# A change to a kernel

A Trainium2 kernel in raw Bass. Each change is traced through the code before it is run; then its result is given, and at the end why.

## The inputs

From the reference program:

~~~python
kernel_name = 'mk_metaformer_d4_conv_nchw256_r2_1d916c'
~~~

The reference program's inputs, by name, type and shape:

~~~text
x: float32 [8, 128, 32, 32]
L0_conv_w_off: float32 [27, 128, 3, 3]
L0_conv_b_off: float32 [27]
L0_conv_w_conv: float32 [128, 1152]
L0_ffn_gate_w: float32 [128, 8]
L0_ffn_gate_b: float32 [8]
L0_ffn_W1: float32 [8, 128, 256]
L0_ffn_b1: float32 [8, 256]
L0_ffn_W2: float32 [8, 256, 128]
L0_ffn_b2: float32 [8, 128]
L1_conv_weight: float32 [128, 128, 3, 3]
L1_conv_bias: float32 [128]
L1_ffn_W_gat: float32 [128, 16]
L1_ffn_att_src: float32 [4, 4]
L1_ffn_att_dst: float32 [4, 4]
L1_ffn_b_gat: float32 [16]
L1_ffn_ln_gamma: float32 [16]
L1_ffn_ln_beta: float32 [16]
L1_ffn_W1: float32 [4, 128, 256]
L1_ffn_b1: float32 [4, 256]
L1_ffn_W2: float32 [4, 256, 128]
L1_ffn_b2: float32 [4, 128]
L1_ffn_edge_index: int32 [2, 524288]
L2_conv_W_in: float32 [128, 512]
L2_conv_conv_w: float32 [256, 1, 4]
L2_conv_conv_b: float32 [256]
L2_conv_W_x: float32 [256, 40]
L2_conv_W_dt: float32 [8, 256]
L2_conv_b_dt: float32 [256]
L2_conv_A_log: float32 [256, 16]
L2_conv_D: float32 [256]
L2_conv_W_out: float32 [256, 128]
L2_ffn_router_w: float32 [8, 128]
L2_ffn_w1: float32 [8, 128, 128]
L2_ffn_b1: float32 [8, 128]
L2_ffn_w2: float32 [8, 128, 128]
L2_ffn_b2: float32 [8, 128]
L3_conv_W: float32 [128, 128, 3, 3]
L3_ffn_gate_w: float32 [128, 8]
L3_ffn_gate_b: float32 [8]
L3_ffn_w1: float32 [8, 128, 512]
L3_ffn_b1: float32 [8, 512]
L3_ffn_w2: float32 [8, 512, 128]
L3_ffn_b2: float32 [8, 128]
~~~

## The kernel

This version passes the check below. Parts that the changes do not touch are left out, as marked.

~~~python
from contextlib import ExitStack
import numpy as np
import concourse.bass as bass
from concourse import mybir
FP32 = mybir.dt.float32
I32 = mybir.dt.int32
U32 = mybir.dt.uint32
BF16 = mybir.dt.bfloat16
ALU = mybir.AluOpType
ACT = mybir.ActivationFunctionType
AX = mybir.AxisListType
P = 128
IMAGES, SIDE = 8, 32
POS = SIDE * SIDE
TOKENS = IMAGES * POS
BLK = 512
BLOCKS = TOKENS // BLK
TILES = TOKENS // P
# ... lines 19 to 22 left out
    def __init__(self, eng, sem, base=0, apart=False):
        self.eng, self.sem, self.base, self.n, self.apart = eng, sem, base, 0, apart
# ... lines 25 to 30 left out
class Core:
    def __init__(self, nc, a, ctx):
# ... lines 33 to 35 left out
        self.ident = ctx.enter_context(nc.sbuf_tensor("identity", [P, P], FP32))
# ... lines 37 to 39 left out
        self.pair = [ctx.enter_context(nc.psum_tensor(f"banks{i}", [P, 2 * BLK], FP32)) for i in range(4)]
        self.bank = [self.pair[i // 2][:, (i % 2) * BLK:(i % 2 + 1) * BLK] for i in range(8)]
    def sem(self, name):
        self.sems.append(self.nc.alloc_semaphore(name=name))
        return self.sems[-1]
# ... lines 45 to 74 left out
def layernorm(K, tag, eps, padded):
    nc = K.nc
    sem = lambda name: K.sem(f"{tag}_{name}")
# ... lines 78 to 87 left out
    def grid(t):
        return t.rearrange("p (y x) -> p y x", x=SIDE) if padded else t
    with ExitStack() as ctx:
        sq = [ctx.enter_context(nc.sbuf_tensor(f"{tag}_sq{h}", [P, BLK], FP32)) for h in range(TURN)]
        row = ctx.enter_context(nc.sbuf_tensor(f"{tag}_row", [1, TOKENS], FP32))
        deal = ctx.enter_context(nc.sbuf_tensor(f"{tag}_deal", [P, TILES + 1], FP32))
        mean, var, scale = K.bank[0:4], K.bank[4:8], K.bank[0:4]
        with nc.Block() as block:
# ... lines 96 to 116 left out
            def _(act):
                act.preload_act_table_set("sqrt_and_others")
                with act.Fori(0, BLOCKS // TURN) as i:
# ... lines 120 to 122 left out
                    for h in range(TURN):
                        act.wait_ge(var_ready, i * TURN + h + 1)
                        act.activation(row[:, columns(i, h)], var[h][0:1, :], ACT.Copy).then_inc(row_ready, 1)
# ... lines 126 to 129 left out
            def _(dve):
# ... lines 131 to 135 left out
                with dve.Fori(0, BLOCKS // TURN) as i:
                    for h in range(TURN):
                        dve.wait_ge(mean_ready, i * TURN + h + 1)
                        dve.tensor_tensor(view(i, h), grid(K.x[:, columns(i, h)]), grid(mean[h][:, :]), ALU.subtract).then_inc(centred, 1)
                dve.wait_ge(rooted, 1)
                dve.reciprocal(deal[:, 0:TILES], deal[:, 0:TILES]).then_inc(inverted, 1)
                with dve.Fori(0, BLOCKS // TURN) as i:
                    for h in range(TURN):
                        dve.wait_ge(spread, i * TURN + h + 1)
                        dve.tensor_tensor(view(i, h), view(i, h), grid(scale[h][:, :]), ALU.mult).then_inc(normed, 1)
# ... lines 146 to 149 left out
        last = pe.matmul(out, weights[:, t, :], rhs, start=(t == 0), stop=(t == TAPS - 1))
    return last
def conv_residual(K, tag, weight, bias=None):
# ... lines 153 to 156 left out
    with ExitStack() as ctx:
# ... lines 158 to 161 left out
        with nc.Block() as block:
# ... lines 163 to 180 left out
            def _(dve):
# ... lines 182 to 185 left out
                else:
# ... lines 187 to 203 left out
                    dve.tensor_scalar(flat, flat, s[:, 5:6], s[:, 4:5], ALU.subtract, ALU.mult).then_inc(w_ready, 1)
# ... lines 205 to 210 left out
MASK_ROWS, DY_ROWS, DX_ROWS, OFF_ROWS = 0, 32, 64, 96
CHUNKS = POS // P
def deformable(K, tag):
    nc, a = K.nc, K.a
    sem = lambda name: K.sem(f"{tag}_{name}")
    STEPS = 2 * TAPS
    LAG = 2
# ... lines 218 to 224 left out
    coarse_ready, rest_ready, middle_ready, fine_ready, grouped, pick_ready = (
        sem("coarse_ready"), sem("rest_ready"), sem("middle_ready"), sem("fine_ready"), sem("grouped"), sem("pick_ready"))
    b_ready, used, added, chain = sem("b_ready"), sem("used"), sem("added"), sem("chain")
    with ExitStack() as ctx:
        sb = lambda n, shape: ctx.enter_context(nc.sbuf_tensor(f"{tag}_{n}", shape, FP32))
# ... lines 230 to 233 left out
        sb16 = lambda n, shape: ctx.enter_context(nc.sbuf_tensor(f"{tag}_{n}", shape, BF16))
        rest, rows = sb("rest", [OFF_ROWS, POS]), sb16("rows", [3 * 32, 3, POS])
        parts = [sb16(n, [OFF_ROWS, POS]) for n in ("coarse", "middle", "fine")]
        pick = sb16("pick", [3 * 32, 32])
# ... lines 238 to 243 left out
        with nc.Block() as block:
            @block.sync
            def _(sp):
                for to, src in ((w_off, "L0_conv_w_off"), (w_conv, "L0_conv_w_conv")):
                    sp.dma_start(to[:, :, :] if to is w_off else to[:, :], a[src]).then_inc(loaded, 16)
                for to, src in ((b_off, "L0_conv_b_off"), (base, "position_rows"), (neg_qy, "neg_qy"), (neg_qx, "neg_qx")):
                    sp.dma_start(to[:, :], a[src]).then_inc(loaded, 16)
                with sp.Fori(0, IMAGES) as i:
                    sp.wait_ge(fine_ready, i + 1)
                    sp.wait_ge(used, i * STEPS + 3)
                    for q in range(3):
                        for m in range(3):
                            sp.dma_start(rows[32 * m:32 * m + 32, q, :], parts[m][32 * q:32 * q + 32, :]).then_inc(grouped, 16)
# ... lines 257 to 298 left out
            def _(act):
# ... lines 300 to 302 left out
                with act.Fori(0, IMAGES) as i:
# ... lines 304 to 307 left out
                    act.copy(parts[0][:, :], off[:, :]).then_inc(coarse_ready, 1)
                    for k in range(0, ZN, 2):
                        if k == ZN // 4:
                            act.wait_ge(rest_ready, i + 1)
                            act.copy(parts[1][:, :], rest[:, :]).then_inc(middle_ready, 1)
                        c, j = k // ZS, k % ZS
                        act.wait_ge(z_made, i * ZN + k + 1)
                        act.copy(z[:, c, j * ZW:(j + 1) * ZW], z_bank[k % 4][:, 0:ZW]).then_inc(z_copied[0], 1)
# ... lines 316 to 323 left out
            def _(dve):
                dve.wait_ge(loaded, 96)
                dve.sem_inc(added, 2)
                for m in range(3):
                    dve.tensor_copy(pick[32 * m:32 * m + 32, :], K.ident[32 * m:32 * m + 32, 32 * m:32 * m + 32]).then_inc(pick_ready, 1)
# ... lines 329 to 332 left out
                with dve.Fori(0, IMAGES) as i:
# ... lines 334 to 339 left out
                    dve.wait_ge(coarse_ready, i + 1)
                    dve.tensor_tensor(rest[:, :], off[:, :], parts[0][:, :], ALU.subtract).then_inc(rest_ready, 1)
                    dve.wait_ge(middle_ready, i + 1)
                    dve.tensor_tensor(parts[2][:, :], rest[:, :], parts[1][:, :], ALU.subtract).then_inc(fine_ready, 1)
# ... lines 344 to 347 left out
                    for s in range(STEPS):
# ... lines 349 to 356 left out
                        dve.tensor_tensor(hats[s % 3][:, :, :], hats[s % 3][:, :, :], hxm[j][:, :].unsqueeze(1).broadcast_to([P, CHUNKS, BLK]), ALU.mult).then_inc(b_ready, 1)
# ... lines 358 to 367 left out
def moe(K, tag, E, F, kind, names):
# ... lines 369 to 374 left out
    R = 3 * E
    with ExitStack() as ctx:
        sb = lambda n, shape, dt=FP32: ctx.enter_context(nc.sbuf_tensor(f"{tag}_{n}", shape, dt))
# ... lines 378 to 381 left out
        pick32, pick = sb("pick32", [R, E]), sb("pick", [R, E], BF16)
        wload, w2_in, pick_in, pick_ready = s("weights_in"), s("w2_in"), s("pick_in"), s("pick_ready")
        with ExitStack() as inner:
            sc = lambda n, shape: inner.enter_context(nc.sbuf_tensor(f"{tag}_{n}", shape, FP32))
# ... lines 386 to 388 left out
            parts = sc("parts", [P, TILES, 3, E])
            coarse, middle = [inner.enter_context(nc.sbuf_tensor(f"{tag}_{n}", [P, TILES, E], BF16)) for n in ("coarse", "middle")]
# ... lines 391 to 397 left out
            with nc.Block() as block:
                @block.sync
                def _(sp):
                    if kind != "given":
                        sp.dma_start(gw[:, :], gwd).then_inc(loaded, 16)
                    sp.dma_start(idx[:, :, :], a[f"index{E}"]).then_inc(idx_in, 16)
# ... lines 404 to 409 left out
                    sp.dma_start(pick32[:, :], a[f"pick{E}"]).then_inc(pick_in, 16)
# ... lines 411 to 428 left out
                def _(act):
# ... lines 430 to 432 left out
                    for _, dst in turns:
                        for g in range(BLOCKS):
                            act.wait_ge(turned, n + 1)
                            act.copy(dst[:, g * BLK:(g + 1) * BLK], K.bank[1 + n % 2][0:R, :]).then_inc(copied, 1)
                            n += 1
                @block.vector
                def _(dve):
# ... lines 440 to 442 left out
                    if kind == "given":
# ... lines 444 to 449 left out
                        dve.tensor_tensor(tmp[:, :, :], v3(L), wide(m1), ALU.subtract).then_inc(shifted, 1)
# ... lines 451 to 456 left out
                    else:
# ... lines 458 to 464 left out
                        dve.tensor_tensor(tmp[:, :, :], v3(L), wide(m1), ALU.subtract).then_inc(shifted, 1)
# ... lines 466 to 493 left out
                    dve.tensor_tensor(parts[:, :, 2, :], v3(tmp), middle[:, :, :], ALU.subtract).then_inc(gated, 1)
# ... lines 495 to 509 left out
        gate_bank, h_bank, y_bank = [K.bank[0], K.bank[1], K.bank[7]], K.bank[2:5], K.bank[5:7]
        gate_spread, hid_ready, act_done, hid_gated, y_ready, added, ychain = (
            s("gate_spread"), s("hidden_ready"), s("activated"), s("hidden_gated"), s("y_ready"), s("added"), s("ychain"))
        LAG = 2
        with nc.Block() as block:
# ... lines 515 to 518 left out
            def _(pe):
# ... lines 520 to 522 left out
                with pe.Fori(0, IMAGES) as i:
                    for h in range(2):
# ... lines 525 to 527 left out
                        for k in range(STEPS + LAG):
                            if k < STEPS:
# ... lines 530 to 533 left out
                                if k % C == 0:
                                    pe.matmul(gate_bank[e % 3][:, :], pick[:, e:e + 1].broadcast_to([R, P]), g16[:, cols], start=True, stop=True).then_inc(gate_spread, 1)
                            if k >= LAG:
                                j = k - LAG
                                pe.wait_ge(hid_gated, n * STEPS + j + 1)
                                pe.matmul(y_bank[h][:, :], w2[:, j, :], hg[j % 3][:, :], start=(j == 0), stop=False)
                        pe.matmul(y_bank[h][:, :], b2[:, :], gT[:, cols], start=False, stop=True).then_inc(y_ready, 1)
            @block.scalar
            def _(act):
# ... lines 543 to 545 left out
                with act.Fori(0, IMAGES) as i:
# ... lines 547 to 552 left out
            def _(dve):
                dve.sem_inc(added, 2)
                dve.wait_ge(pick_in, 16)
                dve.tensor_copy(pick[:, :], pick32[:, :]).then_inc(pick_ready, 1)
                with dve.Fori(0, IMAGES) as i:
                    for h in range(2):
# ... lines 559 to 565 left out
                        blk = K.x[:, bass.ds(i * POS + h * BLK, BLK)]
                        if kind == "first":
                            link = Link(dve, ychain, n * 7, apart=True)
                            y = y_bank[h][:, :]
# ... lines 570 to 580 left out
                        if kind == "norm2":
                            link = Link(dve, ychain, n)
                            link(dve.tensor_tensor(blk, blk, K.pad[:, bass.ds(i * POS + h * BLK, BLK)], ALU.add))
                        dve.tensor_tensor(blk, blk, y_bank[h][:, :], ALU.add).then_inc(added, 1)
D_INNER, D_STATE, D_CONV, DT_RANK = 256, 16, 4, 8
# ... lines 586 to 593 stand in the diff
        return g
    if d == 1:
        return g[:, :, ::-1]
    return g[:, ::-1, :] if d == 2 else g[:, ::-1, ::-1]
def state_space(K, tag):
    nc, a = K.nc, K.a
    sem = lambda name: K.sem(f"{tag}_{name}")
    EXP_AND_LN = "natural_log_exp_and_others"
    RING, B_SLOTS, C_SLOTS, LAG, POOL_LAG = 8, 4, 2, 3, 4
    POOL_STATES = (1, 4, 6, 9, 11)
    DVE_STATES = tuple(s for s in range(D_STATE) if s not in POOL_STATES)
    ND, NP = len(DVE_STATES), len(POOL_STATES)
    loaded, const_ready, diag_ready, chain = sem("loaded"), sem("const_ready"), sem("diag_ready"), sem("chain_act")
    xm_made, conv_made, rows_made, dt_made, gate_made, out_made = [
# ... lines 608 to 613 stand in the diff
    c_spread, weighted_dve, weighted_pool, summed, y_out = [
        sem(n) for n in ("c_spread", "weighted_dve", "weighted_pool", "summed", "y_out")]
    b_in = [sem(f"b_in{q}") for q in range(B_SLOTS)]
# ... lines 617 to 622 stand in the diff
    def by_pool(g, k):
        return g * (2 * NP) + (k // D_STATE) * NP + POOL_STATES.index(k % D_STATE)
    with ExitStack() as ctx:
        sb = lambda n, shape, dt=FP32: ctx.enter_context(nc.sbuf_tensor(f"{tag}_{n}", shape, dt))
        w_in, w_x, w_dt, w_out = sb("w_in", [P, 2 * D_INNER]), sb("w_x", [P, HALVES, ROWS]), sb("w_dt", [ROWS, D_INNER]), sb("w_out", [P, HALVES, P])
        conv_w, conv_b, b_dt, dd = sb("conv_w", [P, HALVES, D_CONV]), sb("conv_b", [P, HALVES]), sb("b_dt", [P, HALVES]), sb("d", [P, HALVES])
        decay_rate = sb("decay_rate", [P, HALVES, D_STATE])
        conv_diag, d_diag = sb("conv_diag", [P, HALVES, D_CONV, P]), sb("d_diag", [P, HALVES, P])
# ... lines 631 to 637 stand in the diff
        carry = sb("carry", [P, HALVES, D_STATE])
        y, sg = sb("y", [P, HALVES, POS]), sb("sg", [P, HALVES, POS])
        row_store = [nc.dram_tensor(f"{tag}_rows{j}", [2 * D_STATE, POS], FP32).ap() for j in range(2)]
        decay = [K.pair[j][:, :].rearrange("p (h t) -> p h t", h=HALVES) for j in range(2)]
        y_bank, c_bank, bank = K.bank[4:6], K.bank[6], K.bank[7]
        both = lambda t: t[:, :].unsqueeze(1).broadcast_to([P, HALVES, BLK])
        piece = lambda c: slice(c * BLK, (c + 1) * BLK)
        grid = lambda t: t.rearrange("p (y x) -> p y x", x=SIDE)
# ... lines 646 to 659 stand in the diff
                        sp.wait_ge(rows_stored, (g + 1) * 16)
                        for k in range(UNITS):
                            s, c = k % D_STATE, k // D_STATE
                            sp.wait_ge(fed, g * UNITS + k + 1)
                            sp.dma_start(b_all[k % B_SLOTS][:, :], row_store[j][s:s + 1, piece(c)].broadcast_to([P, BLK])).then_inc(b_in[k % B_SLOTS], 16)
                            m = k - POOL_LAG
                            if m >= 0 and m % D_STATE in POOL_STATES:
                                n = by_pool(0, m)
                                sp.wait_ge(weighted_pool, by_pool(g, m) + 1)
                                row = D_STATE + m % D_STATE
                                sp.dma_start(c_all[n % C_SLOTS][:, :], row_store[j][row:row + 1, piece(m // D_STATE)].broadcast_to([P, BLK])).then_inc(c_in[n % C_SLOTS], 16)
# ... lines 671 to 674 left out
                with sp.Fori(1, IMAGES) as i:
                    image(i)
                sp.wait_ge(rows_stored, (IMAGES * DIRECTIONS + 1) * 16)
            @block.gpsimd
            def _(pool):
                pool.memset(xp[:, :, 0:D_CONV - 1], 0.0).then_inc(const_ready, 1)
                pool.sem_inc(fed, B_SLOTS)
                pool.sem_inc(weighted_pool, C_SLOTS)
                def gate_image(i):
                    pool.wait_ge(y_out, (i + 1) * (DIRECTIONS * 2 * HALVES) + 2)
# ... lines 685 to 695 stand in the diff
                                pool.tensor_tensor(dtx[c][:, :, :], dt[j][:, :, piece(c)], xs[j][:, :, piece(c)], ALU.mult).then_inc(dtx_ready, 1)
                                pool.wait_ge(dtx_ready, g * 2 + c + 1)
                            pool.wait_ge(b_in[k % B_SLOTS], g * (UNITS // B_SLOTS * 16) + 16 * (k // B_SLOTS + 1))
                            pool.wait_ge(summed, g * UNITS + k + 1)
                            pool.nop(nofuse=True)
                            pool.tensor_tensor(st[k % RING][:, :, :], dtx[c][:, :, :], both(b_all[k % B_SLOTS]), ALU.mult).then_inc(fed, 1)
                            m = k - POOL_LAG
                            if m >= 0 and m % D_STATE in POOL_STATES:
                                n = by_pool(0, m)
                                pool.wait_ge(c_in[n % C_SLOTS], g * (2 * NP // C_SLOTS * 16) + 16 * (n // C_SLOTS + 1))
                                pool.wait_ge(scanned, (g * UNITS + m + 1 + 2) * HALVES)
                                if m < D_STATE:
                                    pool.wait_ge(carried, g * D_STATE + m + 1)
                                pool.nop(nofuse=True)
                                pool.tensor_tensor(st[m % RING][:, :, :], st[m % RING][:, :, :], both(c_all[n % C_SLOTS]), ALU.mult).then_inc(weighted_pool, 1)
                            if d == 0 and k == GATED_AT and not first:
                                gate_image(i - 1)
                image(0, first=True)
                with pool.Fori(1, IMAGES) as i:
                    image(i)
                gate_image(IMAGES - 1)
# ... lines 717 to 723 stand in the diff
                    h, c = PIECES[n]
                    pe.matmul(bank[:, :], w_in[:, h * P:(h + 1) * P], K.pad[:, bass.ds(image * POS + c * BLK, BLK)], start=True, stop=True).then_inc(xm_made, 1)
                def make_conv(q, n):
                    h, c = PIECES[n]
                    for t in range(D_CONV):
                        last = pe.matmul(bank[:, :], conv_diag[:, h, t, :], xp[:, h, c * BLK + t:c * BLK + t + BLK], start=(t == 0), stop=(t == D_CONV - 1))
                    last.then_inc(conv_made, 1)
                def make_rows(q, j, c):
                    for h in range(HALVES):
                        last = pe.matmul(bank[0:ROWS, :], w_x[:, h, :], xs[j][:, h, piece(c)], start=(h == 0), stop=(h == HALVES - 1))
# ... lines 734 to 740 stand in the diff
                def make_out(c):
# ... lines 742 to 751 stand in the diff
                        pe.wait_ge(weighted_pool, by_pool(g, k) + 1 + C_SLOTS)
# ... lines 753 to 776 stand in the diff
                                    pe.wait_ge(dt_ready, (g + 1) * 4)
                                else:
                                    pe.wait_ge(xm_ready, (g + 1) * 4 + n)
                                make_xm(g + 1, i + (d + 1) // DIRECTIONS, n)
                            if k in CONV_AT:
                                n = CONV_AT.index(k)
# ... lines 783 to 786 left out
                            if k in GATE_AT and d in (1, 2):
                                n = GATE_AT.index(k) + 2 * (d - 1)
# ... lines 789 to 793 left out
                            if k in ROWS_AT:
                                n = ROWS_AT.index(k)
                                if n:
                                    pe.wait_ge(rows_ready, (g + 1) * 2 + n)
# ... lines 798 to 802 left out
                            if k in OUT_AT and d == 0 and not first:
                                n = OUT_AT.index(k)
                                pe.wait_ge(rows_ready, (g + 2) * 2)
# ... lines 806 to 809 left out
                            if k in DT_AT:
                                n = DT_AT.index(k)
                                if n:
                                    pe.wait_ge(dt_ready, (g + 1) * 4 + n)
                                else:
                                    pe.wait_ge(rows_ready, (g + 2) * 2)
# ... lines 816 to 829 left out
                pe.wait_ge(rows_ready, 1)
                make_rows(0, 0, 1)
                pe.wait_ge(rows_ready, 2)
                for n in range(4):
                    if n:
                        pe.wait_ge(dt_ready, n)
                    make_dt(0, 0, n)
                image(0, first=True)
# ... lines 838 to 844 stand in the diff
                pe.wait_ge(out_added, IMAGES * 2 - 1)
                make_out(1)
            @block.scalar
            def _(act):
                act.wait_ge(loaded, 16 * 9)
                act.activation(decay_rate[:, :, :], decay_rate[:, :, :], ACT.Exp).then_inc(chain, 1)
                act.wait_ge(chain, 1)
                act.mul(decay_rate[:, :, :], decay_rate[:, :, :], -1.0).then_inc(chain, 1)
                act.wait_ge(chain, 2)
                for h in range(HALVES):
# ... lines 855 to 861 stand in the diff
                    at = c if d < 2 else 1 - c
                    act.copy(grid(xp[:, h, D_CONV - 1 + at * BLK:D_CONV - 1 + (at + 1) * BLK]), flipped(bank[:, :], d)).then_inc(xm_ready, 1)
                def take_conv(q, j, n):
                    h, c = PIECES[n]
                    act.wait_ge(conv_made, q * 4 + n + 1)
                    act.activation(xs[j][:, h, piece(c)], bank[:, :], ACT.Identity, bias=conv_b[:, h:h + 1]).then_inc(raw_ready, 1)
                def silu_xs(q, j):
                    act.wait_ge(raw_ready, (q + 1) * 4)
                    act.activation(xs[j][:, :, :], xs[j][:, :, :], ACT.Silu).then_inc(xs_ready, 1)
                def silu_gate(i):
                    act.wait_ge(gate_ready, (i + 1) * 4)
                    act.activation(sg[:, :, :], sg[:, :, :], ACT.Silu).then_inc(sg_ready, 1)
                def take_gate(i, n):
                    h, c = PIECES[n]
                    act.wait_ge(gate_made, i * 4 + n + 1)
# ... lines 877 to 883 stand in the diff
                    act.activation(dt[j][:, h, piece(c)], bank[:, :], ACT.Relu, bias=b_dt[:, h:h + 1])
                    act.activation(bank[:, :], bank[:, :], ACT.Abs, bias=b_dt[:, h:h + 1]).then_inc(chain, 1)
                def log_dt(q, n):
                    act.wait_ge(chain, q * 8 + 2 * n + 3)
                    act.activation(bank[:, :], bank[:, :], ACT.Exp, scale=-1.0).then_inc(chain, 1)
                    act.wait_ge(chain, q * 8 + 2 * n + 4)
                    act.activation(bank[:, :], bank[:, :], ACT.Ln, bias=1.0).then_inc(logged, 1)
                def image(i, first=False):
                    for d in range(DIRECTIONS):
                        g, j = i * DIRECTIONS + d, d % 2
                        for k in range(UNITS):
# ... lines 895 to 897 left out
                            for h in range(HALVES):
                                act.wait_ge(scanned, g * UNITS * HALVES + k * HALVES + h + 1)
                                act.activation(decay[k % 2][:, h, :], dt[j][:, h, piece(c)], ACT.Exp, scale=decay_rate[:, h, s:s + 1]).then_inc(decay_ready, 1)
                            if k - 1 in XM_AT:
                                take_xm(g + 1, (d + 1) % DIRECTIONS, XM_AT.index(k - 1))
                            if k - 1 in CONV_AT:
                                take_conv(g + 1, 1 - j, CONV_AT.index(k - 1))
# ... lines 905 to 909 left out
                            if k - 1 in GATE_AT and d in (1, 2):
                                n = GATE_AT.index(k - 1) + 2 * (d - 1)
                                if n == 0 and not first:
                                    act.wait_ge(y_gated, i)
# ... lines 914 to 919 stand in the diff
                                log_dt(g + 1, DT_AT.index(k - 2))
                for n in range(4):
                    take_xm(0, 0, n)
                for n in range(4):
                    take_conv(0, 0, n)
                silu_xs(0, 0)
# ... lines 926 to 931 stand in the diff
                image(0, first=True)
                with act.Fori(1, IMAGES) as i:
                    image(i)
# ... lines 935 to 940 stand in the diff
                def finish_dt(q, j, n):
                    h, c = PIECES[n]
                    dve.wait_ge(logged, q * 4 + n + 1)
# ... lines 944 to 950 stand in the diff
                    dve.wait_ge(scanned, (g * UNITS + k + 1 + 2) * HALVES)
                    dve.wait_ge(c_spread, by_dve(g, k) + 1)
                    if k < D_STATE:
                        dve.wait_ge(carried, g * D_STATE + k + 1)
                    dve.tensor_tensor(st[k % RING][:, :, :], st[k % RING][:, :, :], both(c_bank), ALU.mult).then_inc(weighted_dve, 1)
                def take_y(g, d, c):
                    dve.wait_ge(summed, g * UNITS + c * D_STATE + D_STATE + RING)
                    at = c if d < 2 else 1 - c
# ... lines 959 to 965 stand in the diff
                    dve.wait_ge(out_made, i * 2 + c + 1)
                    blk = K.x[:, bass.ds(i * POS + c * BLK, BLK)]
                    dve.scalar_tensor_tensor(blk, bank[:, :], 1.0 / DIRECTIONS, blk, ALU.mult, ALU.add).then_inc(out_added, 1)
                def image(i, first=False):
                    for d in range(DIRECTIONS):
                        g, j = i * DIRECTIONS + d, d % 2
                        for k in range(UNITS):
                            s, c = k % D_STATE, k // D_STATE
                            dve.wait_ge(fed, g * UNITS + k + 1 + B_SLOTS)
                            if k == D_STATE:
                                dve.wait_ge(carried, (g + 1) * D_STATE - 1)
                            if k == D_STATE + 1:
# ... lines 978 to 986 stand in the diff
                            elif d > 0 or not first:
                                weigh(i * DIRECTIONS + d - 1, UNITS - 1)
                            if k == EVAC_AT + D_STATE:
                                take_y(g, d, 0)
                            if k == EVAC_AT and (d > 0 or not first):
                                take_y(i * DIRECTIONS + d - 1, (d - 1) % DIRECTIONS, 1)
                            if k - 1 in OUT_AT and d == 0 and not first:
                                add_out(i - 1, OUT_AT.index(k - 1))
                            if k - 3 in DT_AT:
                                finish_dt(g + 1, 1 - j, DT_AT.index(k - 3))
# ... lines 997 to 999 left out
                with dve.Fori(1, IMAGES) as i:
                    image(i)
                weigh(IMAGES * DIRECTIONS - 1, UNITS - 1)
                take_y(IMAGES * DIRECTIONS - 1, DIRECTIONS - 1, 1)
                add_out(IMAGES - 1, 0)
                add_out(IMAGES - 1, 1)
# ... lines 1006 to 1030 left out
def compare(dve, src, dst, bit, direction):
    low = 1 << bit
    if direction is None:
        a, b = [t.rearrange("p (m h l) -> p m h l", h=2, l=low) for t in (src, dst)]
# ... lines 1035 to 1041 left out
        last = dve.tensor_tensor(b[:, :, d, :, 1, :], x, z, ALU.min if d else ALU.max)
    return last
def sort_edges(K, tag, keys, tables, zeros):
    nc, a = K.nc, K.a
    sem = lambda name: K.sem(f"{tag}_{name}")
# ... lines 1047 to 1049 left out
    with ExitStack() as ctx:
# ... lines 1051 to 1054 left out
        with nc.Block() as block:
            @block.sync
            def _(sp):
# ... lines 1058 to 1061 left out
                for table in tables:
                    n, width = EDGES // P // ZERO_ROWS, ZERO_ROWS * table.shape[1]
                    sp.dma_start(table.rearrange("(p n e) f -> p n (e f)", p=P, n=n), zeros[:, 0:width].unsqueeze(1).broadcast_to([P, n, width])).then_inc(cleared, 16)
# ... lines 1065 to 1084 left out
            def move(eng, scalar, layout, k, q, dst):
                out, src = dst[:, q * 8 * P:(q + 1) * 8 * P], K.pair[q][:, :]
# ... lines 1087 to 1109 left out
            def _(dve):
# ... lines 1111 to 1126 left out
                for what, layout, bit, direction, k in plan:
                    src, dst = keys[cur][:, :], keys[1 - cur][:, :]
# ... lines 1129 to 1141 left out
def graph_attention(K, tag):
    nc, a = K.nc, K.a
    sem = lambda name: K.sem(f"{tag}_{name}")
# ... lines 1145 to 1148 left out
    with ExitStack() as ctx:
        sb = lambda n, shape, dt=FP32: ctx.enter_context(nc.sbuf_tensor(f"{tag}_{n}", shape, dt))
# ... lines 1151 to 1154 left out
        with ExitStack() as outer:
# ... lines 1156 to 1159 left out
            with ExitStack() as inner:
                keys = [inner.enter_context(nc.sbuf_tensor(f"{tag}_keys{j}", [P, COLS], FP32)) for j in range(2)]
# ... lines 1162 to 1169 left out
        sb = lambda n, shape, dt=FP32: ctx.enter_context(K.nc.sbuf_tensor(f"{tag}_{n}", shape, dt))
        self.src_idx, self.dstf, self.node_rows, self.dst_rows = src_idx, dstf, node_rows, dst_rows
        self.idx = [sb(f"idx{j}", [P, LANE + 1], I32) for j in range(2)]
        self.rows = [sb(f"rows{j}", [P, LANE, HEADS, 1 + EXPERTS1]) for j in range(2)]
# ... lines 1174 to 1189 left out
def count_edges(K, tag, keys, lo, src_idx, dstf, count, first, end, chunks, sources):
    nc, a = K.nc, K.a
    sem = lambda name: K.sem(f"{tag}_{name}")
# ... lines 1193 to 1197 left out
    with ExitStack() as ctx:
        sb = lambda n, shape, dt=FP32: ctx.enter_context(nc.sbuf_tensor(f"{tag}_{n}", shape, dt))
# ... lines 1200 to 1205 left out
        with nc.Block() as block:
# ... lines 1207 to 1217 left out
            def _(pe):
                pe.wait_ge(all_ones, 1)
                pe.matmul(K.bank[1][:, 0:1], ones[:, :], real[:, :], start=True, stop=True).then_inc(counted_real, 1)
# ... lines 1221 to 1233 left out
                pe.matmul(K.bank[3][:, 0:TILES], ones[:, :], count[:, :], start=True, stop=True).then_inc(summed, 1)
            @block.vector
            def _(dve):
# ... lines 1237 to 1264 left out
                with dve.Fori(0, EC) as c:
                    with dve.If(busy > c):
# ... lines 1267 to 1274 left out
                        dve.tensor_tensor(count[:, :], count[:, :], K.bank[0][:, 0:TILES], ALU.add).then_inc(added, 1)
# ... lines 1276 to 1287 left out
def node_tables(K, tag, h, asrc, adst, node_rows, dst_rows):
    nc, a = K.nc, K.a
    sem = lambda name: K.sem(f"{tag}_{name}")
    loaded, made, chain, stored = sem("loaded"), sem("made"), sem("chain"), sem("stored")
    HE = HEADS * EXPERTS1
    with ExitStack() as ctx:
        sb = lambda n, shape, dt=FP32: ctx.enter_context(nc.sbuf_tensor(f"{tag}_{n}", shape, dt))
# ... lines 1295 to 1325 left out
    sem = lambda name: K.sem(f"{tag}_{name}")
# ... lines 1327 to 1343 left out
def edge_pass(K, tag, dstf, dst_at_start, edge_rows, runs, chunks, sources):
    nc = K.nc
    sem = lambda name: K.sem(f"{tag}_{name}")
    W = 1 + EXPERTS1
    rows, begin, rows_in, first_in = sources.rows, sources.begin, sources.rows_in, sources.first_in
    start_in, used, chain = [sem("start_in0"), sem("start_in1")], sem("used"), sem("chain")
    exp_in, exp_out, stored = sem("exp_in"), sem("exp_out"), [sem("stored0"), sem("stored1")]
    with ExitStack() as ctx:
        sb = lambda n, shape, dt=FP32: ctx.enter_context(nc.sbuf_tensor(f"{tag}_{n}", shape, dt))
# ... lines 1353 to 1358 left out
        with nc.Block() as block:
# ... lines 1360 to 1406 left out
            def _(dve):
# ... lines 1408 to 1414 left out
                with dve.Fori(0, EC // 2) as i:
                    for j in range(2):
                        c = i * 2 + j
                        with dve.If(busy > c):
# ... lines 1419 to 1435 left out
                            dve.tensor_tensor(both[:, 0, :, :], both[:, 0, :, :], m[:, :, 1:], ALU.subtract).then_inc(exp_in, 1)
# ... lines 1437 to 1457 left out
def join_runs(K, tag, runs, run_rows):
    nc = K.nc
    sem = lambda name: K.sem(f"{tag}_{name}")
    turned, taken, chain, exp_in, exp_out, back, laid, stored = (
        sem("turned"), sem("taken"), sem("chain"), sem("exp_in"), sem("exp_out"), sem("back"), sem("laid"), sem("stored"))
    with ExitStack() as ctx:
        t = [ctx.enter_context(nc.sbuf_tensor(f"{tag}_{n}", [ROW, RUNS], FP32)) for n in ("top", "sums", "firsts", "lasts")]
        run_top = ctx.enter_context(nc.sbuf_tensor(f"{tag}_run_top", [ROW, RUNS + 1], FP32))
        top, sums, firsts, lasts = t
        GROUPS = EC // 8
        with nc.Block() as block:
            @block.tensor
            def _(pe):
# ... lines 1471 to 1481 left out
                for g in range(2):
                    src = run_top[:, 1:] if g == 0 else lasts[:, :]
# ... lines 1484 to 1526 left out
def node_scores(K, tag, count, first, end, h, asrc, adst, edge_rows, run_rows):
    nc, a = K.nc, K.a
    sem = lambda name: K.sem(f"{tag}_{name}")
    chain, loaded, idx_ready, ends_in, runs_in, exp_in, exp_out, root_in, root_out = [
        sem(n) for n in ("chain", "loaded", "idx_ready", "ends_in", "runs_in", "exp_in", "exp_out", "root_in", "root_out")]
    W, HE = 1 + EXPERTS1, HEADS * EXPERTS1
    with ExitStack() as ctx:
        sb = lambda n, shape, dt=FP32: ctx.enter_context(nc.sbuf_tensor(f"{tag}_{n}", shape, dt))
# ... lines 1535 to 1541 left out
        with nc.Block() as block:
# ... lines 1543 to 1560 left out
            def _(dve):
# ... lines 1562 to 1596 left out
                row = lambda t: t[:, :].unsqueeze(2).broadcast_to([P, TILES, HE])
# ... lines 1598 to 1613 left out
        K = Core(nc, a, ctx)
# ... lines 1615 to 1634 left out
def layouts(v):
# ... lines 1636 to 1643 left out
    for to, src, at in ((DY_ROWS, 0, y), (DX_ROWS, TAPS, x), (MASK_ROWS, 2 * TAPS, 0 * x)):
# ... lines 1645 to 1652 left out
    w_x = v["L2_conv_W_x"]
# ... lines 1654 to 1671 left out
    for e in (4, 8):
        out[f"pick{e}"] = np.tile(np.eye(e, dtype=f32), (3, 1))
# ... lines 1674 to 1685 left out
~~~

## The check

Each version is built for the chip and then run in the instruction-level simulator with its race detector on. The run must end, and the outputs must be finite and agree with the reference within bounds. A version can fail by a data race, a semaphore race, a deadlock, NaN or inf, wrong values, a read of memory that it has not written, or a refusal by the build. The simulator fills memory that was never written with NaN and refuses most reads of bytes that still belong to an earlier tile.

## Change 1, to the kernel above

~~~diff
--- before.py
+++ after.py
@@ -586,8 +586,8 @@
 HALVES = D_INNER // P
 DIRECTIONS = 4
 UNITS = 2 * D_STATE
-ROWS = 2 * D_STATE + DT_RANK
-W_X_AT = 4 * D_STATE
+DT_ROWS = 96
+ROWS = DT_ROWS + DT_RANK
 def flipped(t, d):
     g = t.rearrange("p (y x) -> p y x", x=SIDE)
     if d == 0:
@@ -608,6 +608,7 @@
         sem(n) for n in ("xm_made", "conv_made", "rows_made", "dt_made", "gate_made", "out_made")]
     xm_ready, raw_ready, xs_ready, rows_ready, logged, dt_ready = [
         sem(n) for n in ("xm_ready", "raw_ready", "xs_ready", "rows_ready", "logged", "dt_ready")]
+    coarse_ready, remnant_ready, finer_ready, split_done = [sem(n) for n in ("coarse_ready", "remnant_ready", "finer_ready", "split_done")]
     gate_ready, sg_ready, y_gated, out_added = [sem(n) for n in ("gate_ready", "sg_ready", "y_gated", "out_added")]
     rows_stored, dtx_ready, fed, decay_ready, scanned, carried = [
         sem(n) for n in ("rows_stored", "dtx_ready", "fed", "decay_ready", "scanned", "carried")]
@@ -617,6 +618,7 @@
     c_in = [sem(f"c_in{q}") for q in range(C_SLOTS)]
     XM_AT, CONV_AT, GATE_AT, SILU_AT, ROWS_AT, OUT_AT, DT_AT = (0, 1, 2, 3), (4, 5, 6, 7), (8, 9), 9, (11, 12), (13, 14), (15, 19, 23, 27)
     STORE_AT, EVAC_AT, GATED_AT, GATE_SILU = 24, 3, 9, 3
+    LEAVE_AT, FINER_AT, FINE_AT = 20, (21, 22), 29
     PIECES = [(h, c) for c in range(2) for h in range(HALVES)]
     def by_dve(g, k):
         return g * (2 * ND) + (k // D_STATE) * ND + DVE_STATES.index(k % D_STATE)
@@ -631,7 +633,9 @@
         xp = sb("xp", [P, HALVES, D_CONV - 1 + POS])
         xs, dt = [[sb(f"{n}{j}", [P, HALVES, POS]) for j in range(2)] for n in ("xs", "dt")]
         dtx = [sb(f"dtx{j}", [P, HALVES, BLK]) for j in range(2)]
-        rest = [sb(f"rest{j}", [ROWS, POS]) for j in range(2)]
+        rest, remnant = sb("rest", [ROWS, POS]), sb("remnant", [DT_ROWS, POS])
+        pick = sb("pick", [DT_ROWS, 2 * D_STATE], BF16)
+        parts = [sb(f"parts{j}", [DT_ROWS, POS], BF16) for j in range(2)]
         b_all = [sb(f"b_all{j}", [P, BLK]) for j in range(B_SLOTS)]
         c_all = [sb(f"c_all{j}", [P, BLK]) for j in range(C_SLOTS)]
         st = [sb(f"state{j}", [P, HALVES, BLK]) for j in range(RING)]
@@ -646,14 +650,14 @@
         with nc.Block() as block:
             @block.sync
             def _(sp):
-                for to, src in ((w_in[:, :], a["L2_conv_W_in"]), (w_x[:, :, :], a["L2_conv_W_x"][:, :, W_X_AT:W_X_AT + ROWS]),
-                                (w_dt[2 * D_STATE:ROWS, :], a["L2_conv_W_dt"]), (w_out[:, :, :], a["L2_conv_W_out"]),
+                for to, src in ((w_in[:, :], a["L2_conv_W_in"]), (w_x[:, :, :], a["L2_conv_W_x"]),
+                                (w_dt[DT_ROWS:ROWS, :], a["L2_conv_W_dt"]), (w_out[:, :, :], a["L2_conv_W_out"]),
                                 (conv_w[:, :, :], a["L2_conv_conv_w"]), (conv_b[:, :], a["L2_conv_conv_b"]), (b_dt[:, :], a["L2_conv_b_dt"]),
                                 (dd[:, :], a["L2_conv_D"]), (decay_rate[:, :, :], a["L2_conv_A_log"])):
                     sp.dma_start(to, src).then_inc(loaded, 16)
                 def store_rows(q, j):
                     sp.wait_ge(rows_ready, q * 2 + 2)
-                    sp.dma_start(row_store[j], rest[j][0:2 * D_STATE, :]).then_inc(rows_stored, 16)
+                    sp.dma_start(row_store[j], rest[0:2 * D_STATE, :]).then_inc(rows_stored, 16)
                 def image(i):
                     for d in range(DIRECTIONS):
                         g, j = i * DIRECTIONS + d, d % 2
@@ -685,11 +689,28 @@
                     pool.wait_ge(sg_ready, i + 1)
                     pool.nop(nofuse=True)
                     pool.tensor_tensor(y[:, :, :], y[:, :, :], sg[:, :, :], ALU.mult).then_inc(y_gated, 1)
+                def leave_remnant(q, j):
+                    pool.wait_ge(coarse_ready, q * 2 + 2)
+                    pool.nop(nofuse=True)
+                    pool.tensor_tensor(remnant[:, :], rest[0:DT_ROWS, :], parts[j][:, :], ALU.subtract).then_inc(remnant_ready, 1)
+                def leave_fine(q, j):
+                    pool.wait_ge(finer_ready, q * 2 + 2)
+                    pool.nop(nofuse=True)
+                    pool.tensor_tensor(parts[j][64:96, :], remnant[64:96, :], parts[j][64:96, :], ALU.subtract).then_inc(split_done, 1)
+                    pool.wait_ge(split_done, q + 1)
+                leave_remnant(0, 0)
+                pool.wait_ge(remnant_ready, 1)
+                leave_fine(0, 0)
                 def image(i, first=False):
                     for d in range(DIRECTIONS):
                         g, j = i * DIRECTIONS + d, d % 2
                         for k in range(UNITS):
                             c = k // D_STATE
+                            if k == LEAVE_AT:
+                                leave_remnant(g + 1, 1 - j)
+                            if k == FINE_AT:
+                                pool.wait_ge(fed, g * UNITS + k + B_SLOTS)
+                                leave_fine(g + 1, 1 - j)
                             if k % D_STATE == 0:
                                 pool.wait_ge(dt_ready, g * 4 + 2 * c + 2)
                                 pool.nop(nofuse=True)
@@ -717,7 +738,7 @@
             @block.tensor
             def _(pe):
                 pe.wait_ge(loaded, 16 * 9)
-                pe.wait_ge(const_ready, 2)
+                pe.wait_ge(const_ready, 5)
                 pe.wait_ge(diag_ready, HALVES * (D_CONV + 1))
                 pe.sem_inc(summed, RING)
                 def make_xm(q, image, n):
@@ -734,7 +755,7 @@
                     last.then_inc(rows_made, 1)
                 def make_dt(q, j, n):
                     h, c = PIECES[n]
-                    pe.matmul(bank[:, :], w_dt[2 * D_STATE:ROWS, h * P:(h + 1) * P], rest[j][2 * D_STATE:ROWS, piece(c)], start=True, stop=True).then_inc(dt_made, 1)
+                    pe.matmul(bank[:, :], w_dt[DT_ROWS:ROWS, h * P:(h + 1) * P], rest[DT_ROWS:ROWS, piece(c)], start=True, stop=True).then_inc(dt_made, 1)
                 def make_gate(image, n):
                     h, c = PIECES[n]
                     pe.matmul(bank[:, :], w_in[:, D_INNER + h * P:D_INNER + (h + 1) * P], K.pad[:, bass.ds(image * POS + c * BLK, BLK)], start=True, stop=True).then_inc(gate_made, 1)
@@ -742,10 +763,12 @@
                     for h in range(HALVES):
                         last = pe.matmul(bank[:, :], w_out[:, h, :], y[:, h, piece(c)], start=(h == 0), stop=(h == HALVES - 1))
                     last.then_inc(out_made, 1)
-                def add_up(g, j, k):
+                def add_up(g, d, k):
+                    j = d % 2
                     c = k // D_STATE
                     if k % D_STATE == 0:
                         pe.wait_ge(y_out, g * 4 + 2 * c + 2)
+                    if k % D_STATE == 0 and d > 0:
                         for h in range(HALVES):
                             pe.matmul(y_bank[h][:, :], d_diag[:, h, :], xs[j][:, h, piece(c)], start=True, stop=False)
                     if k % D_STATE in POOL_STATES:
@@ -753,24 +776,24 @@
                     else:
                         pe.wait_ge(weighted_dve, by_dve(g, k) + 1 + 1)
                     for h in range(HALVES):
-                        last = pe.matmul(y_bank[h][:, :], K.ident[:, :], st[k % RING][:, h, :], start=False, stop=(k % D_STATE == D_STATE - 1))
+                        last = pe.matmul(y_bank[h][:, :], K.ident[:, :], st[k % RING][:, h, :], start=(d == 0 and k % D_STATE == 0), stop=(k % D_STATE == D_STATE - 1))
                     last.then_inc(summed, 1)
                 def image(i, first=False):
                     for d in range(DIRECTIONS):
                         g, j = i * DIRECTIONS + d, d % 2
-                        pe.wait_ge(rows_ready, g * 2 + 2)
+                        pe.wait_ge(split_done, g + 1)
                         for k in range(UNITS):
                             s, c = k % D_STATE, k // D_STATE
                             if k >= LAG:
-                                add_up(g, j, k - LAG)
+                                add_up(g, d, k - LAG)
                             elif d > 0:
-                                add_up(g - 1, 1 - j, k - LAG + UNITS)
+                                add_up(g - 1, d - 1, k - LAG + UNITS)
                             elif not first:
-                                add_up(i * DIRECTIONS - 1, 1 - j, k - LAG + UNITS)
+                                add_up(i * DIRECTIONS - 1, DIRECTIONS - 1, k - LAG + UNITS)
                             if s in DVE_STATES:
                                 pe.wait_ge(weighted_dve, by_dve(g, k) + 1)
                                 row = D_STATE + s
-                                pe.matmul(c_bank[:, :], K.ident[0:2 * D_STATE, row:row + 1].broadcast_to([2 * D_STATE, P]), rest[j][0:2 * D_STATE, piece(c)], start=True, stop=True).then_inc(c_spread, 1)
+                                pe.matmul(c_bank[:, :], pick[:, row:row + 1].broadcast_to([DT_ROWS, P]), parts[j][:, piece(c)], start=True, stop=True).then_inc(c_spread, 1)
                             if k in XM_AT:
                                 n = XM_AT.index(k)
                                 if n == 0:
@@ -838,7 +861,7 @@
                 with pe.Fori(1, IMAGES) as i:
                     image(i)
                 for k in range(UNITS - LAG, UNITS):
-                    add_up(IMAGES * DIRECTIONS - 1, 1, k)
+                    add_up(IMAGES * DIRECTIONS - 1, DIRECTIONS - 1, k)
                 pe.wait_ge(y_gated, IMAGES)
                 pe.wait_ge(dt_ready, (IMAGES * DIRECTIONS + 1) * 4)
                 make_out(0)
@@ -855,7 +878,7 @@
                     for t in range(D_CONV):
                         act.mul(conv_diag[:, h, t, :], K.ident[:, :], conv_w[:, h, t:t + 1]).then_inc(diag_ready, 1)
                     act.mul(d_diag[:, h, :], K.ident[:, :], dd[:, h:h + 1]).then_inc(diag_ready, 1)
-                act.wait_ge(const_ready, 2)
+                act.wait_ge(const_ready, 5)
                 def take_xm(q, d, n):
                     h, c = PIECES[n]
                     act.wait_ge(xm_made, q * 4 + n + 1)
@@ -877,7 +900,13 @@
                     act.copy(sg[:, h, piece(c)], bank[:, :]).then_inc(gate_ready, 1)
                 def take_rows(q, j, c):
                     act.wait_ge(rows_made, q * 2 + c + 1)
-                    act.copy(rest[j][:, piece(c)], bank[0:ROWS, :]).then_inc(rows_ready, 1)
+                    act.copy(rest[:, piece(c)], bank[0:ROWS, :]).then_inc(rows_ready, 1)
+                    act.wait_ge(rows_ready, q * 2 + c + 1)
+                    act.copy(parts[j][:, piece(c)], rest[0:DT_ROWS, piece(c)]).then_inc(coarse_ready, 1)
+                def split_remnant(q, j, n):
+                    act.wait_ge(remnant_ready, q + 1)
+                    rows = slice(32 + 32 * n, 64 + 32 * n)
+                    act.copy(parts[j][rows, :], remnant[rows, :]).then_inc(finer_ready, 1)
                 def take_dt(q, j, n):
                     h, c = PIECES[n]
                     act.wait_ge(dt_made, q * 4 + n + 1)
@@ -914,6 +943,8 @@
                                 take_gate(i, n)
                             if k - 1 in ROWS_AT:
                                 take_rows(g + 1, 1 - j, ROWS_AT.index(k - 1))
+                            if k in FINER_AT:
+                                split_remnant(g + 1, 1 - j, FINER_AT.index(k))
                             if k - 1 in DT_AT:
                                 take_dt(g + 1, 1 - j, DT_AT.index(k - 1))
                             if k - 2 in DT_AT:
@@ -926,6 +957,8 @@
                 act.preload_act_table_set(EXP_AND_LN)
                 take_rows(0, 0, 0)
                 take_rows(0, 0, 1)
+                split_remnant(0, 0, 0)
+                split_remnant(0, 0, 1)
                 for n in range(4):
                     take_dt(0, 0, n)
                     log_dt(0, n)
@@ -935,6 +968,8 @@
             @block.vector
             def _(dve):
                 dve.memset(K.pad[:, TOKENS:TOKENS + POS], 0.0).then_inc(const_ready, 1)
+                for m in range(3):
+                    dve.tensor_copy(pick[32 * m:32 * m + 32, :], K.ident[32 * m:32 * m + 32, 32 * m:32 * m + 32]).then_inc(const_ready, 1)
                 dve.sem_inc(scanned, 2 * HALVES)
                 dve.sem_inc(weighted_dve, 1)
                 dve.sem_inc(y_out, 2)
@@ -944,7 +979,7 @@
                     dve.tensor_tensor(dt[j][:, h, piece(c)], dt[j][:, h, piece(c)], bank[:, :], ALU.add).then_inc(dt_ready, 1)
                 def keep(g, k):
                     dve.wait_ge(scanned, (g * UNITS + k + 1 + 2) * HALVES)
-                    dve.tensor_copy(carry[:, :, k], st[k % RING][:, :, BLK - 1]).then_inc(carried, 1)
+                    dve.scalar_tensor_tensor(carry[:, :, k], decay[(k + 1) % 2][:, 1, 0:HALVES], 0.0, st[k % RING][:, :, BLK - 1], ALU.mult, ALU.add).then_inc(carried, 1)
                 def weigh(g, k):
                     if k % D_STATE not in DVE_STATES:
                         return
@@ -959,7 +994,7 @@
                     for h in range(HALVES):
                         to, src = flipped(y[:, h, piece(at)], d), grid(y_bank[h][:, :])
                         if d == 0:
-                            dve.tensor_copy(to, src).then_inc(y_out, 1)
+                            dve.scalar_tensor_tensor(to, grid(xs[0][:, h, piece(c)]), dd[:, h:h + 1], src, ALU.mult, ALU.add).then_inc(y_out, 1)
                         else:
                             dve.tensor_tensor(to, to, src, ALU.add).then_inc(y_out, 1)
                 def add_out(i, c):
@@ -978,9 +1013,9 @@
                                 dve.wait_ge(carried, (g + 1) * D_STATE)
                             for h in range(HALVES):
                                 initial = carry[:, h, s:s + 1] if c else 0.0
+                                dve.wait_ge(decay_ready, g * UNITS * HALVES + k * HALVES + h + 1)
                                 if h and 1 <= k <= D_STATE:
                                     keep(g, k - 1)
-                                dve.wait_ge(decay_ready, g * UNITS * HALVES + k * HALVES + h + 1)
                                 dve.tensor_tensor_scan(st[k % RING][:, h, :], decay[k % 2][:, h, :], st[k % RING][:, h, :], initial, ALU.mult, ALU.add).then_inc(scanned, 1)
                             if k:
                                 weigh(g, k - 1)
~~~

### Trace

1. Hunks in order.
- Constants: DT_ROWS=96, ROWS=104, W_X_AT removed.
- Four new semaphores: coarse_ready, remnant_ready, finer_ready, split_done.
- LEAVE_AT=20, FINER_AT=(21,22), FINE_AT=29.
- Buffers: `rest` becomes single [104,1024]; `remnant`, bf16 `pick` and two bf16 `parts` are added.
- SP: loads all of W_x, puts w_dt at partitions 96:104, stores rows from `rest`.
- Pool: leave_remnant and leave_fine, in a prologue and at k=20 and 29.
- PE: const_ready 5, make_dt at partition 96, add_up by direction with no D matmul when d=0, split_done wait, C spread from `parts`.
- ACT: const_ready 5, coarse copies, split_remnant.
- DVE: pick copies, `keep` through a PSUM read, D term in take_y, moved decay_ready wait.

2. Does the W_x shape fit? The old slice was columns 64 to 104, so at least 104 columns exist. 64 + 40 = 104 matches ROWS if the array ends there. The lines that build it are left out; the constants suggest two more copies of the 32 B/C columns in 0:64. `make_rows` writes bank[0:104], 512 fp32, one bank. `w_dt[96:104]` and `rest[96:104]` both start at 96, a legal row position.

3. Space per partition. rest, remnant, parts and pick take 4096+4096+4096+64=12352, against 8192 before; w_x grows by 512. The function's tensors: 4928 weights, 184 small, 5120 diagonals, 8216 xp, 32768 xs/dt, 8192 dtx, 12352, 8192 b_all, 4096 c_all, 32768 states, 128 carry, 16384 y/sg, giving 133328. K.x at 32768, K.pad near 37000 and identity at 512 bring about 203600 against about 212,800. Other Core tensors are left out; what is visible fits with about 9 KiB spare.

4. Is the three-way split right? take_rows writes coarse on 0:96. leave_remnant gives remnant = rest - coarse. split_remnant n=0 covers rows 32:64 and n=1 covers 64:96, writing bf16(remnant). leave_fine makes rows 64:96 remnant - middle. With the three copies, pick column 16+s has ones at 16+s, 48+s and 80+s, so the matmul sums coarse, middle and fine of C row s. K is 96, both operands bf16, output fp32 PSUM.

5. Who writes pick? Three DVE copies, each raising const_ready; with the pad memset and the Pool memset that is 5. PE and ACT both wait for 5, so no subset meets it.

6. Prologue for q=0. ACT copies rows and waits `rows_ready, q * 2 + c + 1` before reading rest back. coarse_ready reaches 2, Pool makes remnant (remnant_ready 1), ACT splits (finer_ready 2), Pool makes fine and waits split_done 1. PE meanwhile needs only rows_ready 1 and 2 to go on to make_dt. ACT takes dt after the splits. No circle.

7. Can the single `rest` be overwritten early? For g=5, take_rows(6) is at ACT k=12 and 13. Readers of q=5: make_dt, whose dt_made ACT awaited; ACT's own coarse copies and leave_remnant, awaited through remnant_ready 6; the store DMA. SP waits `rows_stored, (g + 1) * 16` before any B load of g=5; Pool waits b_in, DVE waits fed, and ACT at k=12 waits for scan 10. The total (g+1)*16 counts every store issued so far, so it means landing. Ordered.

8. Can `parts[1-j]` be overwritten under PE? Its last reader is the spread at k=31 of g-1. ACT's take_rows(g+1) waits rows_made from a PE matmul issued later, and the Trainium skill's TensorE page states that matmuls complete in program order. Pool's access ended before split_done of that q. `remnant` is rewritten at k=20 only after the earlier leave_fine completed, by `pool.wait_ge(split_done, q + 1)`.

9. Pool reading across cores: leave_remnant and leave_fine keep partitions aligned. The remnant read waits finer_ready, which ACT raises only after remnant_ready. The warning about Q7 cores is met by semaphores.

10. Can the loop deadlock? Pool at k=20 waits coarse_ready 2g+4, given by ACT at k=13. That needs scan 11 and PE's row matmuls at k=11 and 12; Pool has already fed 0 to 19 and weighted up to m=15. ACT at k=21 waits remnant_ready after issuing its decays; on Pool, scan 19 waits only for fed 19. At k=29 Pool waits fed g*32+33, exactly four preset plus k=0..28, then finer_ready from ACT k=22, which needs scan 20. PE at k=23 needs weigh 22 and so decay 22, issued before the second split. PE at the next direction waits split_done g+2, made at Pool k=29 without PE beyond the ring: state 28 needs summed 20, done at PE k=23. Free of a circle.

11. D term at d=0. PE still waits y_out, then the first identity matmul has start=True for k=0 and 16, one per bank; later ones accumulate. Calls for the previous direction pass k=29..31, never a start. For d=1..3 the diagonal matmul keeps start.

12. Does take_y read xs[0] safely? Piece 0 is read at DVE k=19 of d=0. Piece 1 is read at k=3 of d=1. In d=1 ACT take_conv rewrites xs[0] at its k=5..8: piece 0 at 5 and 6, piece 1 at 7 and 8. At k=7 ACT has waited for scan 5, behind take_y in the strict FIFO of VectorE. Piece 0's read is earlier still. Had piece 1 come at k=5, the scan wait, for scan 3, before take_y, would not cover it. The value xs[0]*dd is in natural order, as flipped(d=0) is the identity. One input is PSUM, the other SBUF: legal. dd and the silu result reach DVE through loaded, PE, Pool and fed.

13. `keep` at unit k reads decay[k%2][:,1,0:2], just after decay_ready for h=1 of that k, and before scan h=1. It is exp of a nonpositive number, so times 0.0 is 0 and carry equals the state. ACT rewrites that bank at k+2 after scan k h=1, queued behind keep; ACT's decay k+1 uses the other pair. Shapes are [P,2] on all three. At k=16, the carried wait of (g+1)*16-1 counts keeps 0..14, all issued. The moved wait depends on scan k-2 only, so no hang.

14. Weighing: no fault found. The riskiest new access is the xs[0] piece-1 read in take_y, closed by `act.wait_ge(scanned, g * UNITS * HALVES + k * HALVES + h + 1)` at k=7. Left open are the unseen W_x layout, the Core tensors and the semaphore total with four more. The forecast is a pass.

Verdict before the run: it passes the check (chance of passing: 82 in 100).

### Result

The version passed the check. It also gave the right result on a Trainium2 chip.

## Why change 1 passed

A near version failed with a data race:

~~~text
RaceCondition: Serialization hazard (Pool instruction with Q7 core 0 reading SBUF partitions 64-79 then Pool instruction with Q7 core 4 reading SBUF partitions 64-79): the earlier instruction is Pool instruction #1364 and engine Pool is only synchronized with Pool instructions through #1363 when the current instruction issues; two Q7 cores both reading, or both writing, the same 16 SBUF partitions at the same time can corrupt data and hang the Pool engine (seen on trn2 hardware). Make the Pool engine wait for the earlier instruction's completion before it issues the current one.
Earlier instruction:
[cut]
~~~

From that version to this one:

~~~diff
--- before.py
+++ after.py
@@ -698,5 +698,7 @@
                     pool.nop(nofuse=True)
                     pool.tensor_tensor(parts[j][64:96, :], remnant[64:96, :], parts[j][64:96, :], ALU.subtract).then_inc(split_done, 1)
+                    pool.wait_ge(split_done, q + 1)
                 leave_remnant(0, 0)
+                pool.wait_ge(remnant_ready, 1)
                 leave_fine(0, 0)
                 def image(i, first=False):
@@ -708,4 +710,5 @@
                                 leave_remnant(g + 1, 1 - j)
                             if k == FINE_AT:
+                                pool.wait_ge(fed, g * UNITS + k + B_SLOTS)
                                 leave_fine(g + 1, 1 - j)
                             if k % D_STATE == 0:
~~~

The easiest place to break was the new `leave_fine`. Its operands start at partition 64, so Pool core 0 serves 64-79. The neighbouring Pool multiplies start at 0, where core 4 serves 64-79. By the message's rule, two cores reading or writing the same 16 partitions at once is a hazard, and the engine must await the earlier completion. The Trainium skill's GPSIMD page adds that consecutive Pool instructions are no barrier between cores.

The near version's message has core 0 first, then core 4. The pair is likely `leave_fine` and the next full-width multiply: the `dtx` one after the prologue, or the `st` one at k=29. The message does not name it. The added `pool.wait_ge(split_done, q + 1)` closes this direction.

The opposite direction, core 4 then core 0, is closed at k=29 by `pool.wait_ge(fed, g * UNITS + k + B_SLOTS)`. The value is g*32+33: the preset 4 plus units 0..28, so the multiply of unit 28 has finished. Whether that wait alone is needed is not run. In the prologue `pool.wait_ge(remnant_ready, 1)` orders `leave_remnant`. It looks redundant, because `finer_ready` is raised only after ACT saw `remnant_ready`.

The trace in hindsight. No step decided it on the real risk; the pass was forecast through other checks. Step 9 is false: "leave_remnant and leave_fine keep partitions aligned". The first starts at 0 (core 4 on 64-79), the second at 64 (core 0 on 64-79), and the next full-width multiply was not examined. Step 10 is false: "PE at k=23 needs weigh 22". State 6 is a Pool state, so its `weighted_dve` wait reaches unit 21. Step 13 is false: "depends on scan k-2 only". The in-order ACT at k=22 also stands behind `split_remnant`, which waits for Pool's `remnant_ready`. Steps 2 and 3 rested on left-out lines; the result settles the W_x layout, the space and the semaphore total. Step 10 counted the `fed` wait rightly as 33 but not its purpose.

To carry over. When a Pool instruction is added whose operands start at a partition other than 0, check that Pool waits for the completion of its differently mapped Pool neighbours before and after it, since different Q7 cores then serve the same 16 partitions.
